# A change to a kernel

A Trainium2 kernel in Tile for eight cores. Each change is traced through the code before it is run; then its result is given, and at the end why.

## The inputs

From the reference program:

~~~python
kernel_name = 'mk_seq_postln_d1_jaxref_r2_4bfdb3'
_drawn_inputs = setup_float32
def setup_float32(seed: int=0):
    np.random.seed(seed)
    _w = jnp.asarray
    def _L0_attn_setup():
        import jax, jax.numpy as jnp
        import numpy as np
        NUM_HEADS = 16
        HIDDEN = 512
        HEAD = HIDDEN // NUM_HEADS
        key = jax.random.key(0)
        k1, k2 = jax.random.split(key)
        embeddings = jax.random.normal(k1, (4, 1024, HIDDEN), dtype=jnp.float32)
        w_qkv = jax.random.normal(k2, (HIDDEN, 3 * HIDDEN), dtype=jnp.float32) * (1.0 / np.sqrt(HIDDEN))
        return {'embeddings': embeddings, 'w_qkv': w_qkv}
    _L0_attn_in = _L0_attn_setup()
    def _L0_ffn_setup():
        import jax, jax.numpy as jnp
        import numpy as np
        BLOCK = 16
        _GRID = jnp.array([0.0, 0.5, 1.0, 1.5, 2.0, 3.0, 4.0, 6.0], dtype=jnp.float32)
        _MID = jnp.array([0.25, 0.75, 1.25, 1.75, 2.5, 3.5, 5.0], dtype=jnp.float32)
        def fp4_quant_dequant(x):
            shape = x.shape
            xb = x.reshape(shape[:-1] + (shape[-1] // BLOCK, BLOCK))
            scale = jnp.max(jnp.abs(xb), axis=-1, keepdims=True) / 6.0
            scale = jnp.maximum(scale, jnp.float32(1e-12))
            xn = xb / scale
            idx = jnp.searchsorted(_MID, jnp.abs(xn))
            q = _GRID[idx] * jnp.sign(xn) * scale
            return q.reshape(shape)
        def fp4_linear(x, w):
            xq = fp4_quant_dequant(x)
            wq = fp4_quant_dequant(w)
            return jnp.einsum('bsk,nk->bsn', xq, wq)
        key = jax.random.key(0)
        k1, k2, k3, k4 = jax.random.split(key, 4)
        H, I = (512, 1408)
        x = jax.random.normal(k1, (4, 2048, H), dtype=jnp.float32)
        w_gate = jax.random.normal(k2, (I, H), dtype=jnp.float32) * 0.02
        w_up = jax.random.normal(k3, (I, H), dtype=jnp.float32) * 0.02
        w_down = jax.random.normal(k4, (H, I), dtype=jnp.float32) * 0.02
        return {'x': x, 'w_gate': w_gate, 'w_up': w_up, 'w_down': w_down}
    _L0_ffn_in = _L0_ffn_setup()
    _d = {'L0_attn_embeddings': _L0_attn_in['embeddings'], 'L0_attn_w_qkv': _L0_attn_in['w_qkv'], 'L0_ffn_w_gate': _L0_ffn_in['w_gate'], 'L0_ffn_w_up': _L0_ffn_in['w_up'], 'L0_ffn_w_down': _L0_ffn_in['w_down']}
    _x0 = _d['L0_attn_embeddings']
    _d['L0_attn_embeddings'] = jax.random.normal(jax.random.fold_in(jax.random.key(0), 1), (8, 1024, 512), dtype=_x0.dtype)
    del _x0
    return _d
def setup_float32(seed=0):
    import zlib
    import numpy as np
    out = dict(_drawn_inputs(seed))
    spreads = {}
    factors = {}
    for name, (base, spread) in spreads.items():
        noise = np.random.default_rng([zlib.crc32(name.encode()), seed]).standard_normal(out[name].shape)
        drawn = base * np.exp(spread * noise) if base else spread * noise
        out[name] = jnp.asarray(drawn.astype(out[name].dtype))
    for name, factor in factors.items():
        out[name] = (out[name] * factor).astype(out[name].dtype)
    return out
def setup_inputs():
    return {k: jnp.asarray(v).astype(jnp.bfloat16) for k, v in setup_float32(0).items()}
~~~

## The kernel

This version passes the check below.

~~~python
import numpy as np
import concourse.tile as tile
from concourse import mybir, masks
BF = mybir.dt.bfloat16
F32 = mybir.dt.float32
I32 = mybir.dt.int32
I16 = mybir.dt.int16
ALU = mybir.AluOpType
ACTF = mybir.ActivationFunctionType
AX = mybir.AxisListType
S, H, NH, D, I = 1024, 512, 16, 32, 1408
NT, KT = S // 128, H // 128
NB_I, NB_H = I // 16, H // 16
R = 8
IS, DS = I // R, H // R
GU = KT * IS
SH = 2 * GU + 11 * DS
CH = (8, 3)
CB = (0, 8)
KSPLIT = ((0, 4, 8, 12, 16), (0, 8, 16))
MAGIC32 = 1.5 * 2.0**22
ATT_SCALE = 1.0 / np.sqrt(np.float32(H)).item()
def input_shard_spec():
    ax = ("core_a", "core_b", "hbm")
    return {
        "L0_attn_embeddings": (ax, None, None),
        "L0_ffn_w_gate": (ax, None),
        "L0_ffn_w_up": (ax, None),
        "L0_ffn_w_down": (ax, None),
    }
def kernel(tc: tile.TileContext, ins: dict, outs: list) -> None:
    nc = tc.nc
    x_d = ins["L0_attn_embeddings"]
    wqkv_d = ins["L0_attn_w_qkv"]
    wg_d, wu_d, wd_d = ins["L0_ffn_w_gate"], ins["L0_ffn_w_up"], ins["L0_ffn_w_down"]
    out_d = outs[0]
    V, A, PE, G = nc.vector, nc.scalar, nc.tensor, nc.gpsimd
    from contextlib import ExitStack
    with ExitStack() as es:
        const = es.enter_context(tc.sbuf_pool(name="const", bufs=1))
        wtmp = es.enter_context(tc.sbuf_pool(name="wtmp", bufs=1))
        ov = es.enter_context(tc.sbuf_pool(name="ov", bufs=1))
        pp = es.enter_context(tc.sbuf_pool(name="pp", bufs=8))
        work = es.enter_context(tc.sbuf_pool(name="work", bufs=2))
        stat = es.enter_context(tc.sbuf_pool(name="stat", bufs=4))
        ps_sc = es.enter_context(tc.psum_pool(name="ps_sc", bufs=2))
        ps_av = es.enter_context(tc.psum_pool(name="ps_av", bufs=1))
        ps_gu = es.enter_context(tc.psum_pool(name="ps_gu", bufs=1))
        ps_m = es.enter_context(tc.psum_pool(name="ps_m", bufs=1))
        ident = const.tile([128, 128], BF, name="ident")
        masks.make_identity(nc, ident[:])
        x_sb = const.tile([128, NT, H], BF, name="x_sb")
        wqkv = const.tile([128, KT, 3 * H], BF, name="wqkv")
        xT = const.tile([128, KT, S], BF, name="xT")
        qT = const.tile([128, 2, 4, S], BF, name="qT")
        qmask = const.tile([128, 2], F32, name="qmask")
        kT = const.tile([128, 4, S], BF, name="kT")
        v_sb = const.tile([128, NT, NH, D + 1], BF, name="v_sb")
        w_mine = const.tile([128, SH], BF, name="w_mine")
        w_gu = const.tile([128, R, 2 * GU], BF, name="w_gu")
        w_dn = const.tile([128, R, 11 * DS], BF, name="w_dn")
        w_raw = wtmp.tile([88, 4, H], BF, name="w_raw")
        wd_raw = wtmp.tile([64, I], BF, name="wd_raw")
        wq_v = wqkv_d[:, :].rearrange("(t p) c -> p t c", p=128)
        xv = x_d[0, :, :].rearrange("(t p) c -> p t c", p=128)
        def load_w(part):
            nc.sync.dma_start(out=wqkv[:, :, part * H:(part + 1) * H], in_=wq_v[:, :, part * H:(part + 1) * H])
        def load_x(t):
            nc.sync.dma_start(out=x_sb[:, t:t + 2, :], in_=xv[:, t:t + 2, :])
        load_x(0)
        load_x(2)
        load_w(1)
        load_x(4)
        load_x(6)
        load_w(0)
        load_w(2)
        nc.sync.dma_start(out=w_raw[:, 0:2, :], in_=wg_d[:, :].rearrange("(a p) c -> p a c", p=88))
        nc.sync.dma_start(out=w_raw[:, 2:4, :], in_=wu_d[:, :].rearrange("(a p) c -> p a c", p=88))
        nc.sync.dma_start(out=wd_raw[:], in_=wd_d[:, :])
        V.memset(v_sb[:, :, :, D:D + 1], 1.0)
        mhalf = const.tile([128, 1], F32, name="mhalf")
        V.memset(mhalf[:], -0.5)
        V.memset(qmask[:], 0.0)
        for w in range(2):
            for a in range(2):
                r0 = 64 * a + 32 * w
                V.memset(qmask[r0:r0 + 32, w:w + 1], 1.0)
        def bc(ap, n):
            return ap.unsqueeze(2).broadcast_to([ap.shape[0], ap.shape[1], n])
        def x_transpose(t):
            pool, tag = ((ps_m, "m"), (ps_gu, "gu0"), (ps_gu, "gu1"), (ps_av, "av"))[t % 4]
            pt = pool.tile([128, KT, 128], BF, name="xtp", tag=tag)
            for k in range(KT):
                PE.transpose(pt[:, k, :], x_sb[:, t, k * 128:(k + 1) * 128], ident[:])
            dst = xT[:, :, t * 128:(t + 1) * 128]
            if t % 2:
                A.copy(dst, pt[:])
            else:
                with tc.high_priority():
                    V.tensor_copy(dst, pt[:])
        gu_n = [0]
        open_units = {}
        def gu_tag():
            gu_n[0] += 1
            tag = "gu%d" % (gu_n[0] % 2)
            if tag in open_units:
                open_units.pop(tag)()
            return tag
        def qk_proj(part, hq, th):
            ps = ps_gu.tile([128, 512], F32, name="qkp", tag=gu_tag())
            c0 = part * H + hq * 128
            ts = slice(th * 512, (th + 1) * 512)
            for k in range(KT):
                PE.matmul(ps[:], lhsT=wqkv[:, k, c0:c0 + 128], rhs=xT[:, k, ts],
                          start=(k == 0), stop=(k == KT - 1))
            if part == 1:
                A.copy(kT[:, hq, ts], ps[:])
            else:
                A.mul(qT[:, 0, hq, ts], ps[:], qmask[:, 0:1])
                A.mul(qT[:, 1, hq, ts], ps[:], qmask[:, 1:2])
        def v_proj(t):
            ps = ps_gu.tile([128, 512], F32, name="vp", tag=gu_tag())
            for k in range(KT):
                PE.matmul(ps[:], lhsT=xT[:, k, t * 128:(t + 1) * 128], rhs=wqkv[:, k, 2 * H:3 * H],
                          start=(k == 0), stop=(k == KT - 1))
            with tc.high_priority():
                V.tensor_copy(v_sb[:, t, :, 0:D], ps[:].rearrange("p (h d) -> p h d", d=D))
        def quant_weights(raw, P, nb, half, tag, bufs):
            am = wtmp.tile([P, nb], F32, name="w_am", tag="w_am" + tag, bufs=bufs)
            sc = wtmp.tile([P, nb], F32, name="w_sc", tag="w_sc" + tag, bufs=bufs)
            inv = wtmp.tile([P, nb], F32, name="w_inv", tag="w_inv" + tag, bufs=bufs)
            off = {"d": (0, 5632), "g": (11264, 15360)}[tag]
            t = ov.tile([P, nb, 16], F32, name="w_t", tag="w_t" + tag, bufs=bufs, offset=off[0])
            a = ov.tile([P, nb, 16], F32, name="w_a", tag="w_a" + tag, bufs=bufs, offset=off[1])
            r3 = raw.rearrange("p (b k) -> p b k", k=16)
            V.tensor_reduce(out=am[:], in_=r3, op=ALU.max, axis=AX.X, apply_absolute_value=True)
            V.tensor_scalar(sc[:], am[:], 1.0 / 6.0, 1e-12, op0=ALU.mult, op1=ALU.max)
            V.reciprocal(inv[:], sc[:])
            V.tensor_scalar(inv[:], inv[:], 1.0 - 2.0**-22, None, op0=ALU.mult)
            if half:
                V.tensor_scalar(sc[:], sc[:], 0.5, None, op0=ALU.mult)
            yield
            V.tensor_tensor(out=t[:], in0=r3, in1=bc(inv[:], 16), op=ALU.mult)
            V.tensor_scalar(a[:].bitcast(I32), t[:].bitcast(I32), 0x7F800000, None, op0=ALU.bitwise_and)
            V.tensor_scalar(a[:], a[:], 1.0, MAGIC32, op0=ALU.max, op1=ALU.mult)
            V.tensor_tensor(out=t[:], in0=t[:], in1=a[:], op=ALU.add)
            G.tensor_tensor(out=t[:], in0=t[:], in1=a[:], op=ALU.subtract)
            return t, sc
        def gather(dst, src):
            with tc.collective(replica_groups=[list(range(8))], shared_outs=[dst[:]], sems=1) as cc:
                (recv,) = cc.sems
                inc = cc.remote_dma_broadcast_einops(dst[:], src, remote_sem=recv, repeat="R p f -> S p R f")
                cc.wait_inc(recv, inc, acquire=[dst[:]])
        def weights():
            pend = []
            def gu_out(m, wq):
                ps = ps_m.tile([128, KT, IS], BF, name="wtp", tag="m")
                for k in range(KT):
                    for a in range(2):
                        PE.transpose(ps[:, k, a * 88:(a + 1) * 88],
                                     wq[:, a, 4 * k:4 * (k + 1), :].rearrange("p k b -> p (k b)"), ident[0:88, 0:88])
                dst = w_mine[:, m * GU:(m + 1) * GU].rearrange("p (t f) -> p t f", t=KT)
                src = ps[:].rearrange("p t (b k) -> p t b k", k=16)
                for c in range(2):
                    n = CH[c]
                    A.copy(dst[:, :, 16 * CB[c]:16 * (CB[c] + n)].rearrange("p t (k b) -> p t b k", b=n),
                           src[:, :, CB[c]:CB[c] + n, :])
            wqs = [wtmp.tile([88, 2, 16, NB_H], BF, name="wgu_q", tag="wgu_q%d" % m) for m in range(2)]
            for j in range(4):
                m, a = j // 2, j % 2
                t, sc = yield from quant_weights(w_raw[:, j, :], 88, NB_H, False, "g", 2)
                G.tensor_tensor(out=wqs[m][:, a, :, :].rearrange("p k b -> p b k"), in0=t[:], in1=bc(sc[:], 16), op=ALU.mult)
                yield
            wq = wtmp.tile([64, I], BF, name="wd_q")
            t, sc = yield from quant_weights(wd_raw[:], 64, NB_I, True, "d", 1)
            gu_out(0, wqs[0])
            t4 = t[:].rearrange("p (r b) k -> p r b k", r=R)
            s4 = sc[:].rearrange("p (r b) -> p r b", r=R)
            yield
            gu_out(1, wqs[1])
            gather(w_gu, w_mine[:, 0:2 * GU])
            yield
            yield
            for c in range(2):
                n = CH[c]
                o = wq[:, 128 * CB[c]:128 * (CB[c] + n)].rearrange("p (k r b) -> p r b k", r=R, b=n)
                for b in range(n):
                    V.tensor_tensor(out=o[:, :, b, :], in0=t4[:, :, CB[c] + b, :],
                                    in1=bc(s4[:, :, CB[c] + b], 16), op=ALU.mult)
            yield
            yield
            ps = ps_m.tile([128, 11, DS], BF, name="wdp", tag="m")
            for j in range(11):
                PE.transpose(ps[:, j, :], wq[:, j * 128:(j + 1) * 128], ident[0:64, 0:64])
            A.copy(w_mine[:, 2 * GU:].rearrange("p (j n) -> p j n", n=DS), ps[:])
            gather(w_dn, w_mine[:, 2 * GU:])
        def scores(t, hp, half):
            hq, w = hp // 2, hp % 2
            sc = ps_sc.tile([128, 2, 512], F32, name="sc", tag="sc")
            for j in range(4):
                kt = half * 4 + j
                for a in range(2):
                    PE.matmul(sc[:, a, j * 128:(j + 1) * 128], lhsT=kT[64 * a:64 * a + 64, hq, kt * 128:(kt + 1) * 128],
                              rhs=qT[64 * a:64 * a + 64, w, hq, t * 128:(t + 1) * 128], start=True, stop=True)
            p = pp.tile([128, 2, 512], BF, name="p", tag="p")
            A.activation(p[:], sc[:], ACTF.Exp, scale=ATT_SCALE)
            return p
        def attn_av(t, hp, ps_pair, av, y):
            for a in range(2):
                h = (hp // 2) * 4 + (hp % 2) + 2 * a
                hl = h % 8
                for kt in range(NT):
                    PE.matmul(av[:, hl, :], lhsT=ps_pair[kt // 4][:, a, (kt % 4) * 128:(kt % 4 + 1) * 128],
                              rhs=v_sb[:, kt, h, :], start=(kt == 0), stop=(kt == NT - 1))
            if hp % 4 == 3:
                g = hp // 4
                rd = stat.tile([128, 8], F32, name="rd", tag="rd")
                cx = work.tile([128, 8, D], BF, name="cx", tag="cx")
                if True:
                    V.reciprocal(rd[:], av[:, :, D])
                    V.tensor_tensor(out=cx[:], in0=av[:, :, 0:D], in1=bc(rd[:], D), op=ALU.mult)
                    V.tensor_tensor(out=y[:, g * 256:(g + 1) * 256], in0=cx[:].rearrange("p h d -> p (h d)"),
                                    in1=x_sb[:, t, g * 256:(g + 1) * 256], op=ALU.add)
        bg = []
        def run_bg(budget):
            while bg and budget > 0:
                cost, fn = bg.pop(0)
                fn()
                budget -= cost
        def need(T, key):
            while key not in T:
                bg.pop(0)[1]()
        def ln_stats(T, key, y, n, fast):
            st = stat.tile([128, 6], F32, name="st", tag="st" + n)
            mv = stat.tile([128, 2], F32, name="mv", tag="mv" + n)
            r = stat.tile([128, 1], F32, name="r", tag="r" + n)
            def fin():
                V.bn_aggr(mv[:], st[:])
                G.tensor_scalar(r[:], mv[:, 1:2], 1e-5, None, op0=ALU.add)
                G.tensor_tensor(out=r[:], in0=r[:], in1=mhalf[:], op=ALU.pow)
                if not fast:
                    G.tensor_scalar(mv[:, 0:1], mv[:, 0:1], -1.0, None, op0=ALU.mult)
                T[key] = (mv, r, fast)
            return [(0.7, lambda: V.bn_stats(st[:], y())), (0.2, fin)]
        def ln_apply(y, outp, mv, r, fast):
            if fast:
                V.tensor_scalar(outp, y, mv[:, 0:1], r[:], op0=ALU.subtract, op1=ALU.mult)
            else:
                G.tensor_scalar(outp, y, mv[:, 0:1], r[:], op0=ALU.add, op1=ALU.mult)
        def quant(T, key, src, nb, mul, tag, fast):
            m1 = work.tile([128, nb], F32, name="m1", tag="m1" + tag)
            sf = work.tile([128, nb], F32, name="sf", tag="sf" + tag)
            ivb = work.tile([128, nb], BF, name="ivb", tag="ivb" + tag)
            scb = work.tile([128, nb], BF, name="scb", tag="scb" + tag)
            t = work.tile([128, 16, nb], BF, name="qt", tag="qt" + tag)
            e = work.tile([128, 16, nb], BF, name="qe", tag="qe" + tag)
            q = work.tile([128, 16, nb], BF, name="qq", tag="qq" + tag)
            kb = lambda ap: ap.unsqueeze(1).broadcast_to([128, 16, nb])
            eng = V if fast else G
            us = nb * 16 / 960.0
            def scales():
                V.tensor_scalar(sf[:], m1[:], 1.0 / 6.0, 1e-12 * mul, op0=ALU.mult, op1=ALU.max)
                with nc.allow_low_precision(reason="scale rounded to bf16 as the data it multiplies"):
                    V.reciprocal(ivb[:], sf[:])
                G.tensor_copy(scb[:], sf[:])
            def last():
                V.tensor_tensor(out=t[:], in0=t[:], in1=e[:], op=ALU.add)
                eng.tensor_tensor(out=t[:], in0=t[:], in1=e[:], op=ALU.subtract)
                eng.tensor_tensor(out=q[:], in0=t[:], in1=kb(scb[:]), op=ALU.mult)
                T[key] = q[:].rearrange("p k b -> p (k b)")
            h = nb if nb <= 32 else nb // 2
            res = [(h * 16 / 960.0, lambda b0=b0: V.tensor_reduce(out=m1[:, b0:b0 + h],
                    in_=src()[:, :, b0:b0 + h].rearrange("p k b -> p b k"), op=ALU.max, axis=AX.X,
                    apply_absolute_value=True)) for b0 in range(0, nb, h)]
            return res + [
                (0.25 + nb / 110.0, scales),
                (us * (1.0 if tag == "x" else 0.5) + 0.1, lambda: V.tensor_tensor(out=t[:], in0=src(), in1=kb(ivb[:]), op=ALU.mult)),
                (us * 0.25 + 0.1, lambda: V.tensor_scalar(e[:].bitcast(I16), t[:].bitcast(I16), 0x7F80, None, op0=ALU.bitwise_and)),
                (us * 0.25 + 0.1, lambda: V.tensor_scalar(e[:], e[:], 1.0, 96.0, op0=ALU.max, op1=ALU.mult)),
                (us * 0.5 + 0.1, last)]
        def ffn(t, y):
            last = t == NT - 1
            T = {}
            ev = []
            def at(step):
                return lambda fn: ev.append((step, len(ev), fn))
            def fast():
                return last or t >= 6 or state["drain"]
            def push(items):
                bg.extend(items)
                if fast():
                    run_bg(1e9)
            @at(1)
            def _():
                push(ln_stats(T, "ln1", lambda: y[:], "a", fast()))
            @at(3)
            def _():
                need(T, "ln1")
                T["x1"] = work.tile([128, H], BF, name="x1", tag="x1", bufs=3)
                ln_apply(y[:], T["x1"][:], *T["ln1"])
            @at(5)
            def _():
                push(quant(T, "xq", lambda: T["x1"][:].rearrange("p (b k) -> p k b", k=16), NB_H, 1.0, "x", fast()))
            u0 = U0[t]
            @at(u0 - 2)
            def _():
                need(T, "xq")
                pt = ps_gu.tile([128, KT, 128], BF, name="xqp", tag=gu_tag())
                T["xqT"] = work.tile([128, KT, 128], BF, name="xqT", tag="xqT")
                for k in range(KT):
                    PE.transpose(pt[:, k, :], T["xq"][:, k * 128:(k + 1) * 128], ident[:])
                V.tensor_copy(T["xqT"][:], pt[:])
                T["hT"] = work.tile([128, 11, 128], BF, name="hT", tag="hT")
                T["h"] = [work.tile([128, 16, R * n], BF, name="h", tag="h%d" % n) for n in CH]
            def tanh_gate(u):
                c, k0, k1, ps, N = u
                th = work.tile([128, 256], F32, name="th", tag="th")
                sg = work.tile([128, 256], BF, name="sg", tag="sg")
                up = work.tile([128, 256], BF, name="up", tag="up")
                A.activation(th[:, 0:N], ps[:, 0, 0:N], ACTF.Tanh, scale=0.5)
                A.copy(up[:, 0:N], ps[:, 1, 0:N])
                return th, sg, up
            def gate_up(u, th, sg, up):
                c, k0, k1, ps, N = u
                with tc.high_priority():
                    V.scalar_tensor_tensor(out=sg[:, 0:N], in0=th[:, 0:N], scalar=1.0, in1=ps[:, 0, 0:N], op0=ALU.add, op1=ALU.mult)
                (V if fast() else G).tensor_tensor(out=T["h"][c][:, k0:k1, :].rearrange("p k b -> p (k b)"), in0=sg[:, 0:N],
                                                   in1=up[:, 0:N], op=ALU.mult)
            def closer(tag, u, *tiles):
                done = []
                def close():
                    if not done:
                        done.append(1)
                        if open_units.get(tag) is close:
                            del open_units[tag]
                        gate_up(u, *tiles)
                open_units[tag] = close
                return close
            def unit(i, c, k0, k1):
                n = CH[c]
                N = (k1 - k0) * R * n
                def mm(m):
                    for k in range(KT):
                        off = m * GU + k * IS + 16 * CB[c] + k0 * n
                        PE.matmul(T["ps"][:, m, 0:N].rearrange("p (k r b) -> p k r b", k=k1 - k0, r=R), lhsT=T["xqT"][:, k, :],
                                  rhs=w_gu[:, :, off:off + (k1 - k0) * n].rearrange("p r (k b) -> p k r b", b=n),
                                  start=(k == 0), stop=(k == KT - 1))
                def gate():
                    T["tag"] = gu_tag()
                    T["ps"] = ps_gu.tile([128, 2, 256], F32, name="gu", tag=T["tag"])
                    mm(0)
                def up():
                    mm(1)
                    u = (c, k0, k1, T["ps"], N)
                    T["fin%d" % i] = closer(T["tag"], u, *tanh_gate(u))
                if last or t >= 6:
                    at(u0 + 2 * i)(lambda: (gate(), up()))
                else:
                    at(u0 + 2 * i)(gate)
                    at(u0 + 2 * i + 1)(up)
                at(u0 + 2 * i + 2)(lambda: T["fin%d" % i]())
            units = [(c, k0, k1) for c in range(2) for k0, k1 in zip(KSPLIT[c], KSPLIT[c][1:])]
            def quant_h(c, d):
                at(u0 + d)(lambda: push(quant(T, "hq%d" % c, lambda: T["h"][c][:], R * CH[c], 2.0, "h%d" % c, fast())))
            def transpose_h(c, d):
                @at(u0 + d)
                def _():
                    need(T, "hq%d" % c)
                    n = CH[c]
                    pt2 = ps_gu.tile([128, 8, 128], BF, name="hp", tag=gu_tag())
                    for j in range(n):
                        PE.transpose(pt2[:, j, :], T["hq%d" % c][:, j * 128:(j + 1) * 128], ident[:])
                    A.copy(T["hT"][:, CB[c]:CB[c] + n, :], pt2[:, 0:n, :])
            for i, u in enumerate(units):
                unit(i, *u)
            quant_h(0, 9)
            quant_h(1, 13)
            transpose_h(0, 17)
            transpose_h(1, 19)
            tp = u0 + (28 if t < 5 else 21)
            def down(j0, j1):
                if j0 == 0:
                    T["pd"] = ps_m.tile([128, R, DS], F32, name="pd", tag="m")
                for j in range(j0, j1):
                    PE.matmul(T["pd"][:], lhsT=T["hT"][:, j, :], rhs=w_dn[:, :, j * DS:(j + 1) * DS],
                              start=(j == 0), stop=(j == 10))
            for i, (j0, j1) in enumerate(((0, 3), (3, 6), (6, 9), (9, 11))):
                at(tp + i)(lambda j0=j0, j1=j1: down(j0, j1))
            @at(tp + 4)
            def _():
                T["z"] = work.tile([128, H], BF, name="z", tag="z")
                push([(0.6, lambda: V.tensor_tensor(out=T["z"][:], in0=T["pd"][:].rearrange("p r n -> p (r n)"),
                                                    in1=T["x1"][:], op=ALU.add))]
                     + ln_stats(T, "ln2", lambda: T["z"][:], "b", fast()))
            @at(tp + 7)
            def _():
                need(T, "ln2")
                o = work.tile([128, H], BF, name="o", tag="o")
                ln_apply(T["z"][:], o[:], *T["ln2"])
                every = ov.tile([128, R, H], BF, name="every", tag="every", bufs=2, offset=0)
                gather(every, o[:])
                nc.sync.dma_start(out=out_d[:, t * 128:(t + 1) * 128, :].rearrange("r p c -> p r c"), in_=every[:])
            ev.sort(key=lambda x: x[:2])
            now = 0
            while ev:
                if state["drain"]:
                    now = max(now, ev[0][0])
                while ev and ev[0][0] <= now:
                    ev.pop(0)[2]()
                yield
                now += 1
        U0 = (18, 17, 16, 14, 12, 10, 8, 8)
        E = mybir.EngineType
        es.enter_context(tc.manual_schedule(engines={E.PE, E.Activation, E.DVE}))
        for t in range(4):
            x_transpose(t)
        qk_proj(1, 0, 0)
        for t in range(4, 8):
            x_transpose(t)
        qk_proj(0, 0, 0)
        qk_proj(1, 0, 1)
        gens = [weights()]
        state = {"drain": False}
        pending = []
        jobs = []
        for qd in range(1, 4):
            jobs += [(qk_proj, 1, qd, 0), (qk_proj, 1, qd, 1), (qk_proj, 0, qd, 0)]
        vj = [(v_proj, t) for t in range(NT)]
        jobs = jobs[0:3] + vj[0:5] + vj[5:8] + jobs[3:6] + jobs[6:9] + [(qk_proj, 0, qd, 1) for qd in range(4)]
        def flush(lag):
            while len(pending) > lag:
                t, hp, pair = pending.pop(0)
                if hp == 0:
                    state["y"] = work.tile([128, H], BF, name="y", tag="y")
                if hp % 4 == 0:
                    state["av"] = ps_av.tile([128, 8, D + 1], F32, name="av", tag="av")
                attn_av(t, hp, pair, state["av"], state["y"])
                if hp == 7:
                    gens.append(ffn(t, state["y"]))
        def filler(s, ab):
            def job():
                if jobs:
                    j = jobs.pop(0)
                    j[0](*j[1:])
            job()
            if ab:
                flush(3 if s < 6 else 2 if s == 6 else 1)
            for g in list(gens):
                if next(g, "end") == "end":
                    gens.remove(g)
            job()
            run_bg(0.8)
        for s in range(8 * NT):
            t, hp = s // 8, s % 8
            pair = []
            for half in range(2):
                pair.append(scores(t, hp, half))
                filler(s, half) if half == 0 else None
            pending.append((t, hp, pair))
            filler(s, 1)
        flush(0)
        state["drain"] = True
        while gens:
            for g in gens[::-1]:
                if next(g, "end") == "end":
                    gens.remove(g)
~~~

## The check

Each version is built for the chip and then run in the instruction-level simulator with its race detector on. The run must end, and the outputs must be finite and agree with the reference within bounds. A version can fail by a data race, a semaphore race, a deadlock, NaN or inf, wrong values, a read of memory that it has not written, or a refusal by the build. The simulator fills memory that was never written with NaN and refuses most reads of bytes that still belong to an earlier tile. Tile gives a tile its slot at its first write; tiles of one tag take their slots in the order in which the code first writes them, while other ready work may be reordered; a deadlock over slots is found when the kernel is built.

## Change 1, to the kernel above

~~~diff
--- before.py
+++ after.py
@@ -296,7 +296,7 @@
             @at(3)
             def _():
                 need(T, "ln1")
-                T["x1"] = work.tile([128, H], BF, name="x1", tag="x1", bufs=3)
+                T["x1"] = work.tile([128, H], BF, name="x1", tag="x1", bufs=4)
                 ln_apply(y[:], T["x1"][:], *T["ln1"])
             @at(5)
             def _():
@@ -377,7 +377,7 @@
             quant_h(1, 13)
             transpose_h(0, 17)
             transpose_h(1, 19)
-            tp = u0 + (28 if t < 5 else 21)
+            tp = u0 + (28 if t < 4 else 21)
             def down(j0, j1):
                 if j0 == 0:
                     T["pd"] = ps_m.tile([128, R, DS], F32, name="pd", tag="m")
@@ -409,7 +409,7 @@
                     ev.pop(0)[2]()
                 yield
                 now += 1
-        U0 = (18, 17, 16, 14, 12, 10, 8, 8)
+        U0 = (18, 17, 17, 17, 17, 16, 12, 8)
         E = mybir.EngineType
         es.enter_context(tc.manual_schedule(engines={E.PE, E.Activation, E.DVE}))
         for t in range(4):
~~~

### Trace

1. The hunks.
 - `T["x1"]` goes from `bufs=3` to `bufs=4`: pool `work`, 1024 B per partition more.
 - `tp` uses offset 28 for `t < 4`, formerly `t < 5`; only t=4 moves to 21. This places `pd` (tag "m") and the reads of `hT`.
 - `U0` becomes (18,17,17,17,17,16,12,8): it moves `xqT`, the gu0/gu1 units, `quant_h` and `transpose_h` for t=2..6.

2. Space. Per partition, `const` is about 100032 B, `wtmp` 15648, `ov` 19456 (last w_a ends there), `pp` 16384, `work` 50560 + 4·1024 = 54656, `stat` 896. The sum is 207072 B against 208 KiB = 212992 that the Trainium skill's SBUF page gives as usable. It fits with about 5,800 B left.

3. Clock. `filler` runs twice per s, so call c = 2s+ab, 0..127. With lag 1, hp 7 of tile t is flushed at s=8t+8, ab=1, so step n of `ffn(t)` runs at c = 16t+17+n. `jobs` has 21 entries at two per call and is gone by c=10.

4. Can another `gu_tag()` pair fall between `gate` and `up`? These are one call apart for t<6, and the closer is registered only in `up`; two tags taken between would put a new tile on an unfinished slot and stall PE. Starts of units are c = 35, 50, 66, 82, 98, 113, 125 for t=0..6, six gates two calls apart; h transposes are at +17 and +19.
 - t=0: transposes 52, 54; t=1 gates 52, 54. `gens` runs t=0 first, so the transpose precedes the gate.
 - t=1: transposes 67, 69; t=2 gates 66, 68 and ups 67, 69. One tag is taken between, of the other parity. The cases t=2 (83, 85) and t=3 (99, 101) are alike.
 - t=4: 115, 117 against t=5 gates 115, 117, transpose first.
 - t=6: `xqp` at 123 follows t=5's gate at 123; one tag, then up at 124.
 Never two. A same-parity unit left open is closed by `open_units.pop(tag)()`, and each fin is ordered before the next gate of its tile.

5. Is `pd` (one slot) rewritten before the `z` addition is issued? Writes start at c = 63, 78, 94, 110, 119 for t=0..4, with z pushed four calls later: 67, 82, 98, 114, 123. For t=0..2 `need(T, "ln2")` three calls on forces it, at 85 for t=1, well before 94. The tight pair is t=3 to t=4. At c=114, t=6 runs `push(ln_stats(...))` with `fast()` true, after t=3 in `gens`, and `run_bg(1e9)` empties `bg`. So z is issued at 114, before 119.

6. Slots of x1. Written at c = 16t+20; tile 4 (84) needs tile 0 read (67), tile 5 (100) needs 82, tile 6 (116) needs 98, tile 7 needs 114. All earlier, closed by the fourth slot. `hT` spans 52–66, 67–81, 83–97, 99–113, 115–122: no more than two slots needed.

7. Inputs of h. `quant_h(0, 9)` follows fin3 at u0+8; `quant_h(1, 13)` follows fin5 at u0+12. These offsets are unchanged. xq is pushed at step 5 and needed at u0-2, at least 6.

8. Drain. t=4 finishes at c=126. Remaining: t=5 at now=31 (33, 35, 37, 38, 39, 40, 41, 44), t=6 at now=15 (16, 18, 20, 21, 22, 24, 25, 29, 31, 33...), t=7 from 1. One group per round: t=5 uses `pd` in rounds 3–6 and z in 7; t=6 in 10–13 and z in 14; t=7 starts in 16. Order by t holds, and pushes run at once. t=5's gates and ups are all done by c=124, while t=6 and t=7 do `gate(), up()` together. Their units may interleave, but at most two are open, matching `th` and `up` with two slots.

9. Other two-slot tags in the drain: t=7's `hT` is first written in round 14, after t=5's last read in round 6; its `xqT` comes in round 4, after t=5's last read at c=124. Its hq0 scratch comes in round 10, after t=5's transpose in round 1. `every` is allocated in order 5, 6, 7 in rounds 8, 15, 21, so two slots rotate behind their stores.

10. Forecast. No arithmetic changes and no operand changes form. The riskiest new access is t=4's `pd` at c=119, five calls after t=3's z; t=6's `run_bg(1e9)` closes it. A pass is expected.

Verdict before the run: it passes the check (chance of passing: 89 in 100).

### Result

The version passed the check.

## Why change 1 passed

A near version deadlocked:

~~~text
concourse.bass_interp.DeadlockException: Deadlock detected!
Tile x1_4342 (needed by I-4343, InstTensorScalarPtr from kernel.py::247) is waiting for a slot of tag 'x1' (without tag= or offset=, a tile's tag is its name) of pool 'work' (bufs=3); all of that tag's slots are held by x1_2814, x1_3344, x1_3882.
Tile gu_4346 (needed by I-4347, InstMatmult from kernel.py::345) is waiting for a slot of tag 'gu0' of pool 'ps_gu' (bufs=1); all of that tag's slots are held by gu_4315.
If the tiles on a line above must be live at the same time, raise bufs= for their tag or give some of them another tag.
[cut]
~~~

From that version to this one:

~~~diff
--- before.py
+++ after.py
@@ -297,5 +297,5 @@
             def _():
                 need(T, "ln1")
-                T["x1"] = work.tile([128, H], BF, name="x1", tag="x1", bufs=3)
+                T["x1"] = work.tile([128, H], BF, name="x1", tag="x1", bufs=4)
                 ln_apply(y[:], T["x1"][:], *T["ln1"])
             @at(5)
@@ -378,5 +378,5 @@
             transpose_h(0, 17)
             transpose_h(1, 19)
-            tp = u0 + (28 if t < 5 else 21)
+            tp = u0 + (28 if t < 4 else 21)
             def down(j0, j1):
                 if j0 == 0:
~~~

The easiest place to break was the last `x1`. In the drain, `for g in gens[::-1]` runs tile 7 before tile 4, and `ffn(7)` writes `x1` in round 2. Its `fast()` is true, so the write is `V.tensor_scalar` on the manually ordered DVE.

With `bufs=3` the slots belong to tiles 4, 5 and 6. With `t < 5`, tile 4 has `tp` = 17 + 28 = 45 and adds `T["x1"]` into `z` at step 49. It has run step 46 at call 127, so `z` comes in round 3, behind tile 7's write on DVE. The write waits for a slot that only a later DVE instruction can free. The message shows this: `x1_4342`, needed by an InstTensorScalarPtr, with three holders. The `gu0` line is likely a consequence, since the `gate_up` closing that unit is also on DVE.

Here `bufs=4` gives tile 7 the slot of tile 3, whose `z` was issued at call 114. `t < 4` also puts tile 4's `tp` at 38 and pushes its `z` at call 123; `need(T, "ln2")` issues it by call 126, before the drain. By the code either edit alone orders the read first; neither was run alone. The deciding rule, from the message and the stated slot rule, is that a first write waits until a holder's last reader is done, so that reader must not sit behind it on one ordered engine.

On a chip. No chip run of this version is shown, and a pass in the simulator leaves that open.

The trace in hindsight. The forecast was right. Step 6 decided it: with the fourth slot, tile 7 needs tile 3's `x1`, read at call 114. The recount agrees on the 207072 B total, on the unit starts 35 to 125, on the z calls 67, 82, 98, 114 and 123, and on the drain rounds.

Step 8 lists the drain rounds without naming the reverse walk `gens[::-1]`; in the near version tile 7's `x1` write in round 2 comes before tile 4's `z` in round 3 in either walk order. Step 10 calls tile 4's `pd` the riskiest access; the near run instead broke at `x1`. The pass settles the `gu` interleaving, the `pd` rotation and the space sum for the checker only.

To carry over. When pipelined tiles are restaggered, run the drain by hand in its own generator order: for each rotating tag, check that the last reader of the slot being reused is issued before the new first write on the same ordered engine.
